# A change to a kernel

A Trainium2 kernel in raw Bass. Each change is traced through the code before it is run; then its result is given, and at the end why.

## The inputs

From the reference program:

~~~python
kernel_name = 'mk_gnn_preln_d1_gnn_r16_8da1f6'
~~~

The reference program's inputs, by name, type and shape:

~~~text
x: float32 [6250, 64]
src: int32 [206250]
dst: int32 [206250]
edge_attr_64: float32 [206250, 64]
L0_gnn_enc_node_w: float32 [64, 64]
L0_gnn_enc_node_b: float32 [64]
L0_gnn_enc_edge_w: float32 [64, 64]
L0_gnn_enc_edge_b: float32 [64]
L0_gnn_ln_g: float32 [4, 64]
L0_gnn_ln_b: float32 [4, 64]
L0_gnn_mlp1_w: float32 [4, 64, 128]
L0_gnn_mlp1_b: float32 [4, 128]
L0_gnn_mlp_ln_g: float32 [4, 128]
L0_gnn_mlp_ln_b: float32 [4, 128]
L0_gnn_mlp2_w: float32 [4, 128, 64]
L0_gnn_mlp2_b: float32 [4, 64]
L0_gnn_t: float32 [4]
~~~

## The kernel

This version passes the check below. Parts that the changes do not touch are left out, as marked.

~~~python
import concourse.bass as bass
from concourse import mybir
from contextlib import ExitStack
N_NODES = 6250
N_EDGES = 206250
C = 64
BANK = 512
C2 = 2 * C
LAYERS = 4
P = 128
STREAMS = 4
LANES = 32
N = 256
W = 2 * N
BLOCKS = N // LANES
CHUNKS = 202
PAIRS = CHUNKS // 2
N2 = 2 * N
W2 = 2 * W
QUADS = CHUNKS // 4
SLOT_PAIRS = (QUADS + 1, QUADS)
assert CHUNKS % 4 == 2
QUARTER = CHUNKS * N
# ... lines 24 to 30 stand in the diff
GROUPS = TILES // GROUP
assert GROUPS * GROUP == TILES
WIDTHS = (4, 7, 7, 7, 7, 7, 6, 4)
NODE_GROUPS = len(WIDTHS)
FIRST = tuple(sum(WIDTHS[:i]) for i in range(NODE_GROUPS))
assert sum(WIDTHS) == TILES and max(WIDTHS) <= GROUP
FIND = 512
FIND_BLOCKS = EDGE_ROWS // FIND
SEEK = TILES + 2
assert FIND_BLOCKS * FIND == EDGE_ROWS
PIECES = 6
TARGETS = 3
EMPTY_ROW = EDGE_ROWS
# ... lines 44 to 49 stand in the diff
def build_program(nc, x, src, dst, dst_blocks, few, ids, attr, enc_w, edge_w, w1, w2, rows, columns, final_row, consts, out):
    f32, bf16, i32 = mybir.dt.float32, mybir.dt.bfloat16, mybir.dt.int32
    ALU = mybir.AluOpType
    ACT = mybir.ActivationFunctionType
    AXIS = mybir.AxisListType
    ds = bass.ds
# ... lines 56 to 80 stand in the diff
        w1_s = sb("w1_s", [C + 1, C2])
        w2_s = sb("w2_s", [C2, C + 2])
        rows_s = sb("rows_s", [P, 3 * C])
# ... lines 84 to 95 left out
        dst_i = sb("dst_i", [P, COLS + 1], i32)
        resets_s = sb("resets_s", [P, COLS], bf16)
        few_i = sb("few_i", [P, FIND_BLOCKS - 1 + PIECES], i32)
# ... lines 99 to 101 left out
        ids_i = sb("ids_i", [P, 3], i32)
        ids_f = sb("ids_f", [P, 3])
        seek = sb("seek", [P, SEEK])
        found = sb("found", [P, 2, SEEK])
        block_i = sb("block_i", [P, SEEK], i32)
        find_tmp = sb("find_tmp", [P, 10, SEEK])
# ... lines 108 to 126 stand in the diff
        arena = sb("arena", [P, TILES * C2])
        ends = arena[:, :].rearrange("p (t w) -> p t w", t=TILES)
        found_rows = [arena[:, 2048 + FIND * i:2048 + FIND * i + FIND].bitcast(i32) for i in range(GROUP)]
        x_s = sb("x_s", [P, TILES * C])
        h = sb("h", [P, TILES * C])
        tab = sb("tab", [P, TILES * C])
# ... lines 133 to 150 left out
        head_parts = sb("head_parts", [HEADS, 4])
        head_m = sb("head_m", [HEADS, 2])
# ... lines 153 to 158 left out
        psum = ctx.enter_context(nc.psum_tensor("psum", [P, 8 * BANK], f32))
        logit = [psum[:, BANK * s:BANK * s + W] for s in range(2)]
        weight = [psum[:, BANK * (2 + s):BANK * (2 + s) + W] for s in range(2)]
        wmsg = psum[:, 4 * BANK:4 * BANK + W]
# ... lines 163 to 165 left out
        heads_ps = psum[0:TARGETS, 4 * BANK + 6 * P:4 * BANK + 6 * P + 2 * HEADS]
# ... lines 167 to 193 left out
        reset_in = [sem(f"reset_in{s}") for s in range(2)]
        product_done = sem("product_done")
        product_copied = sem("product_copied")
        product_out = [sem(f"product_out{u}") for u in range(2)]
        turn_done = sem("turn_done")
        summed = sem("summed")
        message_done = sem("message_done")
        logit_done = sem("logit_done")
        scanned = sem("scanned")
        diff_done = sem("diff_done")
        relu_done = sem("relu_done")
        exps_done = sem("exps_done")
        weighted = sem("weighted")
# ... lines 207 to 214 stand in the diff
        counted = sem("counted")
        shifted = sem("shifted")
        end_steps = sem("end_steps")
# ... lines 218 to 224 stand in the diff
        head_done = sem("head_done")
        tail_ps = sem("tail_ps")
        merge_steps = sem("merge_steps")
# ... lines 228 to 256 left out
        pool_passed = sem("pool_passed")
# ... lines 258 to 261 left out
        def wait(eng, s, count):
            if not (isinstance(count, int) and count <= 0):
                eng.wait_ge(s, count)
        def hold(eng, passed, s, count):
            if not (isinstance(count, int) and count <= 0):
                eng.wait_ge(s, count)
                eng.sem_inc(passed, 1)
        def chunk_quads(eng, layer, body, tail=2):
# ... lines 270 to 276 left out
        def pair_quads(eng, layer, body, tail):
            for u in range(2):
                body(layer * CHUNKS + 2 * u, u, 0, u)
            with eng.Fori(1, (PAIRS - tail) // 2) as j:
                for u in range(2):
                    body(layer * CHUNKS + 4 * j + 2 * u, 2 * j + u, j, u)
            for m in range(PAIRS - tail, PAIRS):
# ... lines 284 to 288 left out
        def halves(columns):
            return columns.rearrange("p (q w) -> p q w", q=2)
        def pairs_before(layer, j, u):
            return SLOT_PAIRS[u] * layer + j
        def table_stores(layer):
            return 16 * (GROUPS + NODE_GROUPS * layer)
        def all_layers(eng, body):
            body(0)
            with eng.Fori(1, LAYERS) as layer:
# ... lines 298 to 301 left out
        def _(sp):
            def load_params(layer):
                sp.dma_start(w1_s[:, :], w1[layer]).then_inc(params_in, 16)
                sp.dma_start(w2_s[:, :], w2[layer]).then_inc(params_in, 16)
                sp.dma_start(rows_s[:, :], rows[layer]).then_inc(params_in, 16)
# ... lines 307 to 320 stand in the diff
            sp.dma_start(few_i[:, :], few.to_broadcast([P, FIND_BLOCKS - 1 + PIECES])).then_inc(seek_in, 16)
            sp.dma_start(ids_i[:, :], ids).then_inc(seek_in, 16)
            sp.dma_start(cst[:, :], consts).then_inc(const_in, 16)
            sp.dma_start(x_s[:, :], x).then_inc(x_in, 16)
            sp.dma_start(encw_s[:, :], enc_w).then_inc(const_in, 16)
            sp.dma_start(dst_i[:, :], dst).then_inc(dst_in, 16)
            sp.dma_start(columns_s[:, :], columns).then_inc(const_in, 16)
            sp.dma_start(final_s[:, :], final_row).then_inc(const_in, 16)
# ... lines 329 to 351 stand in the diff
                    sp.wait_ge(rows_ready, n + 2)
                    sp.dma_start(state_v[m], rows_out[u][:, :]).then_inc(rows_stored[u], 16)
                def pair(n, m, j, u):
# ... lines 355 to 373 stand in the diff
                        store_rows(n, m, u)
                pair_quads(sp, layer, pair, tail=LEAD + 2 if isinstance(layer, int) else 3)
                sp.wait_ge(merged_ready, layer + 1)
# ... lines 377 to 381 left out
            layer_body(0)
            with sp.Fori(1, LAYERS) as layer:
                load_params(layer)
# ... lines 385 to 391 stand in the diff
            sp.dma_start(out, arena[:, 0:TILES * C]).then_inc(out_stored, 16)
            sp.wait_ge(out_stored, 16)
# ... lines 394 to 401 stand in the diff
        @block.gpsimd
        def _(pool):
            for t in range(SEEK):
                hold(pool, pool_passed, block_found, t // GROUP + 1)
                hold(pool, pool_passed, counted, t - GROUP + 1)
                pool.indirect_dma_start(
                    found_rows[t % GROUP], None, dst_blocks,
                    bass.IndirectOffsetOnAxis(ap=block_i[:, t:t + 1], axis=0)).then_inc(block_in[t % GROUP], 16)
            def layer_body(layer):
                hold(pool, pool_passed, table_out, table_stores(layer))
                def chunk(n, k, j, i, last):
# ... lines 413 to 419 stand in the diff
                        pool.indirect_dma_start(
                            gathered[u][:, at:at + C], None, table,
# ... lines 422 to 436 stand in the diff
                    pool.indirect_dma_start(
                        head_rows[:, C2 * i:C2 * i + C2], None, state[0:EDGE_ROWS, :],
                        bass.IndirectOffsetOnAxis(ap=head_row_i[0:TARGETS, i:i + 1], axis=0)).then_inc(heads_in, 16)
                hold(pool, pool_passed, empty_out, 16)
                if isinstance(layer, int):
                    pool.wait_ge(end_ready, 1)
                hold(pool, pool_passed, merged_stored, 16 * (layer + 1))
                for i in range(NODE_GROUPS):
                    for tile in range(FIRST[i], FIRST[i] + WIDTHS[i]):
                        pool.indirect_dma_start(
                            ends[:, tile, :], None, state,
                            bass.IndirectOffsetOnAxis(ap=end_i[:, tile:tile + 1], axis=0)).then_inc(ends_part[i], 16)
            all_layers(pool, layer_body)
        @block.tensor
        def _(pe):
            def products(n, j, u, st):
                if st == 0:
                    pe.wait_ge(attr_in[u], 16 * (j + 1))
                wait(pe, product_copied, n)
                for q in range(2):
                    for half in range(2):
                        at, col = N2 * half + N * st, P * (2 * q + half)
                        last = pe.matmul(made_ps[:, N * q:N * q + N], edgew_s[:, col:col + P], attr_s[u][:, at:at + N],
# ... lines 460 to 464 left out
            with pe.Fori(0, GROUPS) as g:
                hold(pe, pe_passed, enc["pre"], g + 1)
# ... lines 467 to 477 left out
            for i in range(2):
                pe.matmul(small_ps[:, TILES * i:TILES * i + TILES], down, found[:, i, 0:TILES], start=True, stop=False,
                          skip_group_check=True)
                last = pe.matmul(small_ps[:, TILES * i + 1:TILES * i + TILES], wrap, found[:, i, 0:TILES - 1], start=False,
# ... lines 482 to 484 left out
            def layer_body(layer):
                pe.wait_ge(mix_ready, layer + 1)
                hold(pe, pe_passed, params_in, 48 * (layer + 1))
                pe.matmul(small_ps[0:C + 1, 0:C2], mix[:, :], w1_s[:, :], start=True, stop=True).then_inc(mixed, 1)
                if isinstance(layer, int):
# ... lines 490 to 514 left out
                def hidden(i):
                    n = layer * NODE_GROUPS + i
                    pe.wait_ge(preT_copied, n + 1)
                    wait(pe, norm_ready, n)
# ... lines 519 to 529 left out
                def conv(i):
                    n = layer * NODE_GROUPS + i
                    pe.wait_ge(normT_ready, n + 1)
                    wait(pe, h_added, n)
# ... lines 534 to 547 left out
        def _(act):
            def copy_products(u, st):
                act.activation(made_s[u][:, W * st:W * st + W], made_ps, ACT.Copy).then_inc(product_copied, 1)
# ... lines 551 to 563 left out
            def encode_tail(g, last):
# ... lines 565 to 567 left out
                act.activation(preT[0:C, :], preT_ps[0:C, :], ACT.Copy).then_inc(enc["Tcopy"], 1)
# ... lines 569 to 571 left out
                act.activation(tab[:, ds(g * GROUP * C, GROUP * C)], conv_ps, ACT.Copy).then_inc(enc["z"], 1)
# ... lines 573 to 578 left out
            for u in range(2):
                act.activation(idx_s[u][:, :], idx_all[:, 2 * BLOCKS * u:2 * BLOCKS * u + 2 * BLOCKS], ACT.Copy).then_inc(idx_ready, 1)
            for n in range(4, 6):
                act.wait_ge(product_done, n + 1)
                act.wait_ge(product_out[0], 16)
                copy_products(0, n % 2)
            def layer_body(layer):
                def copy_idx(m, u):
                    act.activation(idx_s[u][:, :], idx_all[:, ds(m * 2 * BLOCKS, 2 * BLOCKS)], ACT.Copy).then_inc(idx_ready, 1)
# ... lines 588 to 610 stand in the diff
                    act.activation(decay[s][:, :], decay[s][:, :], ACT.Exp, scale=-1.0)
                    act.activation(weight[s], weight[s], ACT.Exp, scale=-1.0).then_inc(exps_done, 1)
                    if s == 1:
                        following = 2 * j + u + 2
                        copy_idx(u if isinstance(j, int) and following >= PAIRS else following, u)
                    if isinstance(layer, int) and (not isinstance(k, int) or k + 2 * LEAD < CHUNKS):
                        if s == 0:
                            act.wait_ge(product_out[1 - u], 16 * (j + 1 + u))
                        act.wait_ge(product_done, n + 2 * LEAD + 1)
# ... lines 620 to 624 left out
                def copy_pre(i):
                    n = layer * NODE_GROUPS + i
                    act.wait_ge(preT_done, n + 1)
                    wait(act, hid_done, n)
                    act.activation(preT[0:C, 0:WIDTHS[i] * P], preT_ps[0:C, 0:WIDTHS[i] * P], ACT.Copy).then_inc(preT_copied, 1)
# ... lines 630 to 639 left out
                def scale_hidden(i):
                    n = layer * NODE_GROUPS + i
                    act.wait_ge(rstd1_done, n + 1)
                    wait(act, normT_done, n)
                    for j in range(WIDTHS[i]):
                        last = act.activation(norm[:, C2 * j:C2 * j + C2], hid_ps[:, C2 * j:C2 * j + C2], ACT.Copy,
                                              scale=rstd1[:, j:j + 1])
                    last.then_inc(norm_ready, 1)
                def relu_norm(i):
                    n = layer * NODE_GROUPS + i
                    act.wait_ge(normT_done, n + 1)
                    wait(act, conv_done, n)
# ... lines 652 to 670 left out
        def _(v):
            v.memset(eps_ln[:, :], EPS_LN)
            v.memset(preT[C:C + 1, :], 1.0)
# ... lines 674 to 679 stand in the diff
            v.tensor_copy(ids_f[:, :], ids_i[:, :]).then_inc(seek_steps, 1)
            v.wait_ge(const_in, 80)
            v.tensor_copy(seek[:, 0:TILES], node_ids)
            v.wait_ge(seek_steps, 1)
            v.tensor_tensor(seek[:, TILES:SEEK], ids_f[:, 0:2], seek_off, ALU.add).then_inc(seek_steps, 1)
# ... lines 685 to 687 left out
            v.tensor_tensor(piece_bias[:, 4:6], piece_bias[:, 4:6], head_tmp[:, 0, :], ALU.mult).then_inc(seek_steps, 1)
            v.wait_ge(seek_steps, 5)
            v.tensor_scalar(piece_bias[:, :], piece_bias[:, :], BIG, -BIG, ALU.mult, ALU.add).then_inc(seek_steps, 1)
# ... lines 691 to 699 left out
            def count_in_blocks(group):
                for t in group:
                    v.wait_ge(block_in[t % GROUP], 16 * (t // GROUP + 1))
                    wait(v, counted, t - 1)
# ... lines 704 to 707 left out
            def mark_resets():
# ... lines 709 to 714 left out
                v.tensor_scalar(resets_s[:, :], apart, -BIG, None, ALU.mult).then_inc(resets_made, 1)
# ... lines 716 to 719 left out
            for g in range(GROUPS):
                for i in range(GROUP):
                    at = (g * GROUP + i) * C
                    last = v.bn_stats(stats[:, 6 * i:6 * i + 6], x_s[:, at:at + C])
# ... lines 724 to 730 left out
                wait(v, enc["pre"], g)
                v.reciprocal(rstd[:, :], dev[:, :]).then_inc(enc["rstd"], 1)
                v.wait_ge(enc["rstd"], g + 1)
                v.scalar_tensor_tensor(shift[:, :], means(moments), -1.0, rstd[:, :], ALU.mult,
                                       ALU.mult).then_inc(enc["shift"], 1)
# ... lines 736 to 738 left out
            v.tensor_tensor(x_s[:, :].rearrange("p (t c) -> p t c", c=C), x_s[:, :].rearrange("p (t c) -> p t c", c=C),
                            final_s[:, :].unsqueeze(1).to_broadcast([P, TILES, C]), ALU.add)
            q1, q2, q3 = (float(QUARTER * i) for i in range(1, 4))
# ... lines 742 to 746 left out
            upto, first, last_in, first_in, odd, even_at, odd_at, row, part, has = (find_tmp[:, i, 0:TILES] for i in range(10))
            v.scalar_tensor_tensor(upto_all, found[:, 0, :], float(FIND), found[:, 1, :], ALU.mult, ALU.add).then_inc(end_steps, 1)
            v.wait_ge(end_steps, 1)
            at, sign, off, low, lane = (head_tmp[:, i, :] for i in range(5))
            v.tensor_scalar(at, upto_all[:, TILES:SEEK], q1, q3, ALU.max, ALU.min).then_inc(end_steps, 1)
            v.wait_ge(end_steps, 2)
            v.tensor_tensor(at, at, head_sign, ALU.mult).then_inc(end_steps, 1)
            v.wait_ge(end_steps, 3)
            v.tensor_tensor(at, at, head_off, ALU.add).then_inc(end_steps, 1)
            v.wait_ge(end_steps, 4)
            at_i, pair_i, low_i, lane_i, block_at = (head_place[:, i, :] for i in range(5))
            v.tensor_copy(at_i, at).then_inc(end_steps, 1)
            v.wait_ge(end_steps, 5)
            v.tensor_scalar(pair_i, at_i, 9, None, ALU.logical_shift_right)
            v.tensor_scalar(low_i, at_i, N2 - 1, None, ALU.bitwise_and)
            v.tensor_scalar(lane_i, at_i, LANES - 1, None, ALU.bitwise_and)
            v.tensor_scalar(block_at, at_i, 5, 2 * BLOCKS - 1, ALU.logical_shift_right, ALU.bitwise_and).then_inc(end_steps, 1)
            v.wait_ge(end_steps, 6)
            v.tensor_copy(at, pair_i)
            v.tensor_copy(low, low_i)
# ... lines 767 to 779 stand in the diff
            v.wait_ge(shifted, 1)
            v.tensor_copy(has, small_ps[:, TILES:2 * TILES]).then_inc(end_steps, 1)
            v.wait_ge(end_steps, 11)
            v.scalar_tensor_tensor(first, small_ps[:, 0:TILES], float(FIND), has, ALU.mult, ALU.add)
# ... lines 784 to 787 left out
            v.tensor_scalar(first_in, first, q1, None, ALU.is_ge)
            v.tensor_tensor(has, upto, first, ALU.is_gt).then_inc(end_steps, 1)
# ... lines 790 to 792 left out
            v.scalar_tensor_tensor(first_in, first, q2, first_in, ALU.is_ge, ALU.add).then_inc(end_steps, 1)
            v.wait_ge(end_steps, 14)
            v.scalar_tensor_tensor(first_in, first, q3, first_in, ALU.is_ge, ALU.add)
            v.scalar_tensor_tensor(even_at, last_in, -float(QUARTER), upto, ALU.mult, ALU.add)
            v.scalar_tensor_tensor(odd_at, last_in, float(QUARTER), first, ALU.mult, ALU.subtract).then_inc(end_steps, 1)
# ... lines 798 to 800 left out
            v.scalar_tensor_tensor(odd_at, odd_at, float(QUARTER), odd, ALU.add, ALU.mult).then_inc(end_steps, 1)
# ... lines 802 to 804 left out
            at_i, pair_i, lane_i, block_at = (place[:, i, 0:TILES] for i in range(4))
# ... lines 806 to 808 left out
            v.tensor_scalar(lane_i, at_i, LANES - 1, None, ALU.bitwise_and)
# ... lines 810 to 815 left out
            v.scalar_tensor_tensor(row, odd, float(STREAMS * N2 // N2), last_in, ALU.mult, ALU.add)
            v.scalar_tensor_tensor(even_at, odd_at, float(2 * BLOCKS), even_at, ALU.mult, ALU.add)
            v.tensor_tensor(part, first_in, last_in, ALU.is_ge).then_inc(end_steps, 1)
            v.wait_ge(end_steps, 22)
            v.scalar_tensor_tensor(row, row, float(N2), even_at, ALU.mult, ALU.add)
            v.tensor_tensor(odd, first_in, last_in, ALU.is_lt).then_inc(end_steps, 1)
            v.wait_ge(end_steps, 23)
            v.tensor_tensor(row, row, part, ALU.mult)
            v.scalar_tensor_tensor(odd, first_in, float(MERGED_ROW), odd, ALU.add, ALU.mult).then_inc(end_steps, 1)
            v.wait_ge(end_steps, 24)
            v.tensor_tensor(row, row, odd, ALU.add).then_inc(end_steps, 1)
            v.wait_ge(end_steps, 25)
            v.scalar_tensor_tensor(row, row, -float(EMPTY_ROW), has, ALU.add, ALU.mult).then_inc(end_steps, 1)
# ... lines 829 to 836 stand in the diff
                v.tensor_tensor(bias_col[:, :], columns_s[:, ds(layer * 6, 2)], columns_s[:, ds(layer * 6 + 2, 2)],
                                ALU.add).then_inc(columns_ready, 1)
                hold(v, dve_passed, columns_ready, layer + 1)
                v.tensor_scalar(mix[0:C, C:C + 1], columns_s[0:C, ds(layer * 6 + 5, 1)], EPS_MSG, None, ALU.add).then_inc(mix_ready, 1)
                hold(v, dve_passed, params_in, 48 * (layer + 1))
                v.tensor_scalar(neg_beta[:, :], beta_row, -1.0, None, ALU.mult)
                v.tensor_scalar(mean_junk[:, 0:C], w2_s[:, 0:C], -1.0 / C, 0.0, ALU.mult, ALU.add, accum_out=neg_means[:, 0:1])
                v.tensor_scalar(mean_junk[:, C:C2], b2_row, -1.0 / C, 0.0, ALU.mult, ALU.add,
                                accum_out=neg_means[:, 1:2]).then_inc(prepare_steps, 1)
                hold(v, dve_passed, prepare_steps, steps + 1)
                v.tensor_scalar(w2c_s[:, :], w2_s[:, 0:C], neg_means[:, 0:1], None, ALU.add)
                v.tensor_scalar(b2c_row[:, :], b2_row, neg_means[:, 1:2], None, ALU.add)
                hold(v, dve_passed, mixed, layer + 1)
                v.tensor_scalar(mean_junk[0:C + 1, :], small_ps[0:C + 1, 0:C2], -1.0 / C2, 0.0, ALU.mult, ALU.add,
                                accum_out=neg_means[0:C + 1, 2:3]).then_inc(prepare_steps, 1)
# ... lines 852 to 862 stand in the diff
                    s, u, st = i % 2, i // 2, i % 2
                    if st == 0:
                        v.wait_ge(edges_in[u], 16 * (pairs_before(layer, j, u) + 1))
                    v.wait_ge(turn_done, n + 1)
                    v.tensor_tensor(turned[s], turned[s], edges[u][:, W * st:W * st + W], ALU.add).then_inc(summed, 1)
# ... lines 868 to 899 stand in the diff
                                             run[1 - s][:, N * q + N - 1:N * q + N], ALU.mult, ALU.add)
                    v.wait_ge(weighted, n + 1)
                    for q in range(2):
                        last = v.tensor_tensor_scan(run[s][:, W + N * q:W + N * q + N], decay[s][:, N * q:N * q + N],
                                                    wmsg[:, N * q:N * q + N], run[1 - s][:, W + N * q + N - 1:W + N * q + N],
                                                    ALU.mult, ALU.add)
                    last.then_inc(accumulated, 1)
                def turn_sums(n, j, i):
                    s, u, st = i % 2, i // 2, i % 2
                    v.wait_ge(accumulated, n + 1)
                    if st == 0:
                        wait(v, rows_stored[u], 16 * pairs_before(layer, j, u))
                    v.transpose(rows_out[u][:, 2 * W * st:2 * W * st + 2 * W].rearrange("p (b x c) -> p x b c", x=4, c=LANES),
                                run[s][:, :]).then_inc(rows_ready, 1)
                def chunk(n, k, j, i, last):
                    early = isinstance(k, int) and k < 2
# ... lines 916 to 920 left out
                        add_products(*following)
                    differences(n, i, last)
# ... lines 923 to 932 stand in the diff
                chunk_quads(v, layer, chunk)
                sums_end = run[1][:, :].rearrange("p (x w) -> p x w", w=N)[:, :, N - 1]
                v.tensor_copy(tails[:, 2:6], sums_end).then_inc(tail_ready, 1)
                hv = h[:, :].rearrange("p (t c) -> p t c", c=C)
                v.tensor_tensor(hv, hv, b2c_row[:, :].unsqueeze(1).to_broadcast([P, TILES, C]), ALU.add).then_inc(b2_added, 1)
                hold(v, dve_passed, heads_in, 96 * (layer + 1))
                v.scalar_tensor_tensor(head_m[:, :], head_parts[:, 0:2], t_col[0:HEADS, :], head_parts[:, 2:4], ALU.mult,
                                       ALU.max).then_inc(head_done, 1)
                v.wait_ge(tail_ps, layer + 1)
                def by_piece(columns):
                    return columns.rearrange("p (q g c) -> p g q c", q=2, c=LANES)
                def split(columns):
                    return columns.rearrange("p (g q c) -> p g q c", q=2, c=LANES)
                full = 4 * C
                v.tensor_tensor(split(merge_arg[:, 0:full]), by_piece(tails_ps[:, 0:2 * P]),
                                piece_bias[0:TARGETS, 0:4].unsqueeze(2).unsqueeze(3).to_broadcast([TARGETS, 4, 2, LANES]), ALU.add)
                v.tensor_tensor(split(merge_arg[:, full:6 * C]), by_piece(heads_ps),
                                piece_bias[0:TARGETS, 4:6].unsqueeze(2).unsqueeze(3).to_broadcast([TARGETS, 2, 2, LANES]),
# ... lines 951 to 955 left out
                v.tensor_tensor(pieces, pieces, merge_max[:, :].unsqueeze(1).to_broadcast([TARGETS, PIECES, C]),
                                ALU.subtract).then_inc(merge_args, 1)
                v.wait_ge(merge_exps, layer + 1)
                for i in range(2):
                    v.tensor_tensor(split(merge_sum[:, PIECES * C * i:PIECES * C * i + full]),
                                    by_piece(tails_ps[:, 2 * P * (i + 1):2 * P * (i + 2)]), split(merge_arg[:, 0:full]), ALU.mult)
                last = v.tensor_tensor(merge_sum[:, :].rearrange("p (x k c) -> p x k c", x=2, c=C)[:, :, 4:6, :],
                                       head_rows[:, :].rearrange("p (k x c) -> p x k c", x=2, c=C),
                                       pieces[:, 4:6, :].unsqueeze(1).to_broadcast([TARGETS, 2, 2, C]), ALU.mult)
# ... lines 965 to 969 left out
                hold(v, dve_passed, gamma_ready, layer + 1)
                hold(v, dve_passed, b2_added, layer + 1)
                def aggregate(i):
                    n, w = layer * NODE_GROUPS + i, WIDTHS[i]
                    hold(v, dve_passed, ends_part[i], 16 * w * (layer + 1))
# ... lines 975 to 978 left out
                    v.tensor_tensor(q, rows[:, :, C:C2], q, ALU.mult).then_inc(quot_steps, 1)
                    v.wait_ge(quot_steps, 2 * n + 2)
                    wait(v, preT_done, n - 1)
                    v.tensor_tensor(pre[i % 2][:, 0:w * C], quot_ps[:, 0:w * C], tab[:, tiles(i, C)], ALU.add).then_inc(pre_ready, 1)
                def invert_hidden(i):
                    n, w = layer * NODE_GROUPS + i, WIDTHS[i]
                    hold(v, dve_passed, dev1_ready, n + 1)
                    v.reciprocal(rstd1[:, 0:w], dev1[:, 0:w]).then_inc(rstd1_done, 1)
                def add_conv(i):
# ... lines 988 to 991 left out
                    for j in range(w):
                        at = C * (FIRST[i] + j)
# ... lines 994 to 999 left out
                def next_table(i):
# ... lines 1001 to 1004 left out
                    for j in range(w):
                        at = C * (FIRST[i] + j)
# ... lines 1007 to 1010 left out
                    v.tensor_tensor(tab[:, tiles(i, C)].rearrange("p (t c) -> p t c", c=C),
                                    quot_ps[:, 0:w * C].rearrange("p (t c) -> p t c", c=C),
                                    neg_beta[:, :].unsqueeze(1).to_broadcast([P, w, C]), ALU.max).then_inc(tab_ready, 1)
# ... lines 1014 to 1023 left out
            v.wait_ge(tab_ready, NODE_GROUPS * LAYERS)
            v.tensor_tensor(arena[:, 0:TILES * C], tab[:, :], x_s[:, :], ALU.add).then_inc(out_ready, 1)
def kernel(**inputs):
    import numpy as np
# ... lines 1028 to 1030 left out
    def arr(name):
        return np.asarray(inputs[name])
    pad_nodes, pad_edges = TILES * P - N_NODES, EDGE_ROWS - N_EDGES
    x = np.concatenate([arr("x"), np.zeros((pad_nodes, C), np.float32)])
    src = np.concatenate([arr("src"), np.zeros(pad_edges, np.int32)])
    dst = np.concatenate([arr("dst"), np.full(pad_edges, N_NODES, np.int32)])
    attr = np.concatenate([arr("edge_attr_64"), np.zeros((pad_edges, C), np.float32)])
    streams = lambda a: np.stack([q if i % 2 == 0 else q[::-1] for i, q in enumerate(np.split(a, STREAMS))])
    at = [QUARTER * i for i in range(STREAMS)]
    pieces = dst[[at[1] - 1, at[1], at[3] - 1, at[3], at[2] - 1, at[2]]]
    few = np.concatenate([dst[FIND - 1:-FIND:FIND], pieces])[None]
    ids = np.zeros((P, 3), np.int32)
    ids[:, 0:2] = dst[at[2]]
    ids[:LANES, 0] = dst[at[2] - 1]
    ids[:TARGETS, 2] = dst[[at[1] - 1, at[2], at[3]]]
    dst_blocks = dst.reshape(FIND_BLOCKS, FIND)
    src, dst, attr = streams(src), streams(dst), streams(attr)
    stream_end = np.full((STREAMS, 1), -1, np.int32)
    windows = np.lib.stride_tricks.sliding_window_view(np.concatenate([dst, stream_end], axis=1), COLS + 1, axis=1)
    g = {k[len("L0_gnn_"):]: arr(k) for k in inputs if k.startswith("L0_gnn_")}
    wide = lambda a: np.broadcast_to(a[..., None, :], a.shape[:-1] + (P, a.shape[-1]))
    edge_w = np.zeros((2, C, 2, 2, STREAMS, LANES), np.float32)
    for i in range(2):
        for pair in range(2):
            edge_w[i, :, :, pair, 2 * pair + i, :] = g["enc_edge_w"].reshape(C, 2, LANES)
    lane = np.arange(P)
    first_head = lane < LANES
    both = lambda a, b: np.stack([a, b], axis=1)
    full = lambda value: np.full(P, value)
    wrap = np.zeros((P, P))
    wrap[P - 1, 0] = 1
    consts = np.concatenate([
        np.eye(P), np.eye(P, k=1), wrap, lane[:, None] + P * np.arange(TILES)[None],
# ... lines 1064 to 1071 stand in the diff
    on_lanes = lambda a: np.tile(a.reshape(LAYERS, 2, LANES), (1, 1, STREAMS))
    on_channels = np.concatenate([incoming_beta, np.zeros((LAYERS, P - C), np.float32)], axis=1)
    columns = np.concatenate([
        on_lanes(incoming_beta), on_lanes(per_layer(g["enc_edge_b"])), wide(g["t"][:, None])[:, None, :, 0], on_channels[:, None]], axis=1)
    data = {
        "x": x.reshape(TILES, P, C).transpose(1, 0, 2).reshape(P, TILES * C),
        "src": src.reshape(STREAMS, CHUNKS, BLOCKS, LANES).transpose(0, 3, 1, 2).reshape(P, CHUNKS * BLOCKS),
# ... lines 1079 to 1082 left out
        "attr": attr.reshape(2, 2, PAIRS, N2, C).transpose(2, 1, 4, 0, 3).reshape(PAIRS, P, W2),
        "enc_w": np.concatenate([g["enc_node_w"], g["enc_node_b"][None]]),
        "edge_w": edge_w.reshape(P, 4 * P),
        "w1": np.concatenate([g["mlp1_w"], g["mlp1_b"][:, None]], axis=1),
        "w2": np.concatenate([g["mlp2_w"], g["mlp_ln_g"][:, :, None], g["mlp_ln_b"][:, :, None]], axis=2),
        "rows": np.concatenate([wide(following(g["ln_g"])), wide(following(g["ln_b"])), wide(g["mlp2_b"])], axis=2),
        "columns": columns.reshape(6 * LAYERS, P).T,
# ... lines 1090 to 1092 left out
    data = {f"in_{k}": np.ascontiguousarray(a) for k, a in data.items()}
    nc = bacc.Bacc("TRN2", target_bir_lowering=False, num_devices=1)
    args = [nc.dram_tensor(k, a.shape, _mybir.dt.from_np(a.dtype), kind="ExternalInput").ap() for k, a in data.items()]
    out = nc.dram_tensor("out_nodes", (P, TILES * C), _mybir.dt.float32, kind="ExternalOutput").ap()
    build_program(nc, *args, out)
    result = run_bass_kernel_spmd(nc, [data], core_ids=[0]).results[0]["out_nodes"]
    return result.reshape(P, TILES, C).transpose(1, 0, 2).reshape(TILES * P, C)[:N_NODES]
~~~

## The check

Each version is built for the chip and then run in the instruction-level simulator with its race detector on. The run must end, and the outputs must be finite and agree with the reference within bounds. A version can fail by a data race, a semaphore race, a deadlock, NaN or inf, wrong values, a read of memory that it has not written, or a refusal by the build. The simulator fills memory that was never written with NaN and refuses most reads of bytes that still belong to an earlier tile. The race detector takes semaphore waits and drains, with what follows from them, as order. Queue order serves between TensorE's matmuls and transposes, except in the row-tile case below; on another engine it does not order a compute instruction's write after an earlier compute instruction's read, whatever the distance. It also counts as data races, when nothing orders them, two engines on one PSUM bank and 32-partition quadrant, reads included; two matmuls from different row tiles of one tiling mode into one bank and quadrant; and two Pool instructions in which different Q7 cores both read or both write the same 16 partitions, the cores being counted from each operand's start partition. A wait on an engine's compute instruction covers its earlier compute instructions. Most reads of SBUF or PSUM bytes last written under another tensor's name are refused, padding included.

## Change 1, to the kernel above

~~~diff
--- before.py
+++ after.py
@@ -24,7 +24,9 @@
 EDGE_ROWS = STREAMS * QUARTER
 COLS = EDGE_ROWS // P
 assert COLS * P == EDGE_ROWS and EDGE_ROWS >= N_EDGES
-RING = 4 * N + 1
+RUN = N2 + 1
+TRACK = 4 * RUN
+EDGE_COLS = W2 + N2 // 2
 LEAD = 3
 TILES = -(-N_NODES // P)
 GROUP = 7
@@ -44,6 +46,8 @@
 MERGED_ROW = EDGE_ROWS + 1
 STATE_ROWS = MERGED_ROW + TARGETS
 HEADS = 2 * LANES
+TRACK_PARTS = 4
+TRACK_ROWS = HEADS // TRACK_PARTS
 EPS_MSG = 1e-7
 EPS_LN = 1e-5
 BIG = 1e38
@@ -56,25 +60,24 @@
     table = nc.dram_tensor("node_table", (TILES * P, C), f32, kind="Internal").ap()
     state = nc.dram_tensor("edge_state", (STATE_ROWS, C2), f32, kind="Internal").ap()
     resets = nc.dram_tensor("resets", (P, COLS), bf16, kind="Internal").ap()
-    edge_rows = nc.dram_tensor("edge_rows", (PAIRS, P, W2), f32, kind="Internal").ap()
-    head_msg = nc.dram_tensor("head_msg", (PAIRS * HEADS * W2, 1), f32, kind="Internal").ap()
-    head_max = nc.dram_tensor("head_max", (PAIRS * HEADS * W2, 1), f32, kind="Internal").ap()
+    edge_rows = nc.dram_tensor("edge_rows", (PAIRS, P, EDGE_COLS), f32, kind="Internal").ap()
+    tracks = nc.dram_tensor("tracks", (HEADS * PAIRS * TRACK, 1), f32, kind="Internal").ap()
     table_v = table.rearrange("(t p) c -> p t c", p=P)
     state_v = state[0:EDGE_ROWS, :].rearrange("(m p r) c -> m p (r c)", m=PAIRS, p=P)
     resets_v = resets.rearrange("(g q) n -> g (q n)", g=STREAMS).rearrange("g (m n) -> m g n", n=N2)
-    head_msg_v = head_msg.rearrange("(m p w) o -> m p (w o)", m=PAIRS, p=HEADS)
-    head_max_v = head_max.rearrange("(m p q w) o -> m p q (w o)", m=PAIRS, p=HEADS, q=2)
+    tracks_v = tracks.rearrange("(a m p w) o -> m a p (w o)", a=TRACK_PARTS, m=PAIRS, w=TRACK)
     ctx = ExitStack()
     with ctx:
         def sb(name, shape, dt=f32):
             return ctx.enter_context(nc.sbuf_tensor(name, shape, dt))
         def sem(name):
             return ctx.enter_context(nc.semaphore(name))
-        cst = sb("cst", [P, 3 * P + TILES + 10])
+        cst = sb("cst", [P, 3 * P + TILES + 12])
         ident, down, wrap = (cst[:, P * i:P * i + P] for i in range(3))
         node_ids = cst[:, 3 * P:3 * P + TILES]
-        seek_off, head_sign, head_off, head_base, head_row_base = (
-            cst[:, 3 * P + TILES + 2 * i:3 * P + TILES + 2 * i + 2] for i in range(5))
+        seek_off, head_sign, head_off, head_row_base = (
+            cst[:, 3 * P + TILES + 2 * i:3 * P + TILES + 2 * i + 2] for i in range(4))
+        head_base = cst[:, 3 * P + TILES + 8:3 * P + TILES + 12]
         encw_s = sb("encw_s", [C + 1, C])
         edgew_s = sb("edgew_s", [P, 4 * P])
         columns_s = sb("columns_s", [P, 6 * LAYERS])
@@ -108,19 +111,22 @@
         place = sb("place", [P, 4, SEEK], i32)
         end_i = sb("end_i", [P, TILES], i32)
         head_tmp = sb("head_tmp", [P, 5, 2])
+        head_at = sb("head_at", [P, 4])
         head_place = sb("head_place", [P, 5, 2], i32)
-        head_i = sb("head_i", [P, 2], i32)
+        head_i = sb("head_i", [P, 4], i32)
         head_row_i = sb("head_row_i", [P, 2], i32)
         piece_bias = sb("piece_bias", [P, PIECES])
         gathered = [sb(f"gathered{u}", [P, W2]) for u in range(2)]
-        edges = [sb(f"edges{u}", [P, W2]) for u in range(2)]
+        edges = [sb(f"edges{u}", [P, EDGE_COLS]) for u in range(2)]
         attr_s = [sb(f"attr_s{u}", [P, W2]) for u in range(2)]
-        made_s = [sb(f"made_s{u}", [P, W2]) for u in range(2)]
+        made_s = [sb(f"made_s{u}", [P, EDGE_COLS]) for u in range(2)]
+        made_resets = [made_s[u][:, W2:EDGE_COLS].bitcast(bf16) for u in range(2)]
         idx_all = sb("idx_all", [P, CHUNKS * BLOCKS], i32)
         idx_s = [sb(f"idx_s{u}", [P, 2 * BLOCKS], i32) for u in range(2)]
-        reset_s = [sb(f"reset_s{u}", [P, N2], bf16) for u in range(2)]
-        message = [sb(f"message{u}", [P, W2]) for u in range(2)]
-        maxima = sb("maxima", [P, 2 * RING])
+        reset_s = [edges[u][:, W2:EDGE_COLS].bitcast(bf16) for u in range(2)]
+        track = [sb(f"track{u}", [P, TRACK]) for u in range(2)]
+        message = [track[u][:, 0:2 * RUN] for u in range(2)]
+        maxima = [track[u][:, 2 * RUN:4 * RUN] for u in range(2)]
         decay = [sb(f"decay{s}", [P, W]) for s in range(2)]
         run = [sb(f"run{s}", [P, 2 * W]) for s in range(2)]
         rows_out = [sb(f"rows_out{u}", [P, 2 * 2 * W]) for u in range(2)]
@@ -207,8 +213,7 @@
         accumulated = sem("accumulated")
         rows_ready = sem("rows_ready")
         rows_stored = [sem(f"rows_stored{s}") for s in range(2)]
-        msg_stored = [sem(f"msg_stored{s}") for s in range(2)]
-        max_stored = [sem(f"max_stored{s}") for s in range(2)]
+        track_stored = [sem(f"track_stored{s}") for s in range(2)]
         seek_steps = sem("seek_steps")
         block_found = sem("block_found")
         block_in = [sem(f"block_in{i}") for i in range(GROUP)]
@@ -218,7 +223,6 @@
         end_ready = sem("end_ready")
         head_ready = sem("head_ready")
         carry_ready = sem("carry_ready")
-        carry_moved = sem("carry_moved")
         tail_steps = sem("tail_steps")
         tail_ready = sem("tail_ready")
         heads_in = sem("heads_in")
@@ -307,14 +311,15 @@
             def load_attr(m, u):
                 wait(sp, product_done, 2 * m - 2)
                 sp.dma_start(attr_s[u][:, :], attr[m]).then_inc(attr_in[u], 16)
-            def store_products(m, u):
+            def load_resets(m, u):
+                sp.dma_start(made_resets[u],
+                             resets_v[m].unsqueeze(1).to_broadcast([STREAMS, LANES, N2])).then_inc(reset_in[u], 16)
+            def store_products(m, j, u):
                 sp.wait_ge(product_copied, 2 * m + 2)
+                sp.wait_ge(reset_in[u], 16 * (j + 1))
                 sp.dma_start(edge_rows[m], made_s[u][:, :]).then_inc(product_out[u], 16)
             def load_edges(m, u):
                 sp.dma_start(edges[u][:, :], edge_rows[m]).then_inc(edges_in[u], 16)
-            def load_resets(m, u):
-                sp.dma_start(reset_s[u][:, :],
-                             resets_v[m].unsqueeze(1).to_broadcast([STREAMS, LANES, N2])).then_inc(reset_in[u], 16)
             sp.dma_start(edgew_s[:, :], edge_w).then_inc(const_in, 16)
             load_attr(0, 0)
             load_attr(1, 1)
@@ -329,23 +334,25 @@
             sp.dma_start(idx_all[:, :], src).then_inc(idx_in, 16)
             load_params(0)
             for u in range(2):
-                store_products(u, u)
                 load_attr(2 + u, u)
             sp.wait_ge(made, 1)
             sp.dma_start(state[EMPTY_ROW:EMPTY_ROW + 1, :], empty[:, :]).then_inc(empty_out, 16)
-            for u in range(2):
-                sp.wait_ge(product_out[u], 16)
-                load_edges(u, u)
             sp.wait_ge(resets_made, 1)
             sp.dma_start(resets, resets_s[:, :]).then_inc(resets_out, 16)
             sp.wait_ge(resets_out, 16)
             for u in range(2):
                 load_resets(u, u)
+            for u in range(2):
+                store_products(u, 0, u)
+            for u in range(2):
+                sp.wait_ge(product_out[u], 16)
+                load_edges(u, u)
+                load_resets(2 + u, u)
             with sp.Fori(0, GROUPS) as g:
                 sp.wait_ge(enc["z"], g + 1)
                 sp.dma_start(table_v[:, ds(g * GROUP, GROUP), :],
                              tab[:, ds(g * GROUP * C, GROUP * C)].rearrange("p (t c) -> p t c", c=C)).then_inc(table_out, 16)
-            store_products(2, 0)
+            store_products(2, 1, 0)
             load_attr(4, 0)
             def layer_body(layer):
                 def store_rows(n, m, u):
@@ -355,19 +362,17 @@
                     known = isinstance(j, int)
                     after = u if known and m + 2 >= PAIRS else m + 2
                     if isinstance(layer, int):
+                        if not known or m + 2 < PAIRS:
+                            sp.wait_ge(product_out[u], 16 * (j + 2))
+                        if not known or m + LEAD + 1 < PAIRS:
+                            load_resets(m + LEAD + 1, u)
                         if not known or m + LEAD < PAIRS:
-                            store_products(m + LEAD, 1 - u)
+                            store_products(m + LEAD, j + 1 + u, 1 - u)
                         if not known or m + LEAD + 2 < PAIRS:
                             load_attr(m + LEAD + 2, 1 - u)
-                    sp.wait_ge(summed, n + 2)
-                    if isinstance(layer, int) and not (known and m + 2 >= PAIRS):
-                        sp.wait_ge(product_out[u], 16 * (j + 2))
+                    sp.wait_ge(scanned, n + 2)
                     load_edges(after, u)
-                    sp.wait_ge(message_done, n + 2)
-                    sp.dma_start(head_msg_v[m], message[u][LANES:LANES + HEADS, :]).then_inc(msg_stored[u], 16)
-                    sp.wait_ge(scanned, n + 2)
-                    load_resets(after, u)
-                    sp.dma_start(head_max_v[m], halves(maxima[LANES:LANES + HEADS, :])[:, :, N2 * u:N2 * u + N2]).then_inc(max_stored[u], 16)
+                    sp.dma_start(tracks_v[m], track[u][LANES:LANES + HEADS, :]).then_inc(track_stored[u], 16)
                     if not (isinstance(m, int) and m == 0):
                         store_rows(n - 2, m - 1, 1 - u)
                     if isinstance(m, int) and m == PAIRS - 1:
@@ -385,7 +390,7 @@
                 layer_body(layer)
             for u in range(2):
                 sp.wait_ge(edges_in[u], 16 * (pairs_before(LAYERS, 0, u) + 1))
-                sp.wait_ge(reset_in[u], 16 * (pairs_before(LAYERS, 0, u) + 1))
+                sp.wait_ge(reset_in[u], 16 * SLOT_PAIRS[u])
                 sp.wait_ge(attr_in[u], 16 * SLOT_PAIRS[u])
                 sp.wait_ge(product_out[u], 16 * SLOT_PAIRS[u])
             sp.wait_ge(out_ready, 1)
@@ -394,8 +399,7 @@
             sp.wait_ge(table_out, table_stores(LAYERS))
             for u in range(2):
                 sp.wait_ge(rows_stored[u], 16 * SLOT_PAIRS[u] * LAYERS)
-                sp.wait_ge(msg_stored[u], 16 * SLOT_PAIRS[u] * LAYERS)
-                sp.wait_ge(max_stored[u], 16 * SLOT_PAIRS[u] * LAYERS)
+                sp.wait_ge(track_stored[u], 16 * SLOT_PAIRS[u] * LAYERS)
             sp.wait_ge(merged_stored, 16 * LAYERS)
             sp.wait_ge(empty_out, 16)
             sp.wait_ge(resets_out, 16)
@@ -413,7 +417,6 @@
                     u, st = i // 2, i % 2
                     if st == 0:
                         hold(pool, pool_passed, idx_ready, PAIRS * layer + (2 if isinstance(k, int) and k == 0 else 2 * j + u + 1))
-                        hold(pool, pool_passed, turn_done, n - 2)
                     for b in range(BLOCKS):
                         at = W * st + C * b
                         col = BLOCKS * st + b
@@ -422,15 +425,13 @@
                             bass.IndirectOffsetOnAxis(ap=idx_s[u][:, col:col + 1], axis=0)).then_inc(rows_in[i], 16)
                 chunk_quads(pool, layer, chunk)
                 for u in range(2):
-                    hold(pool, pool_passed, msg_stored[u], 16 * SLOT_PAIRS[u] * (layer + 1))
-                    hold(pool, pool_passed, max_stored[u], 16 * SLOT_PAIRS[u] * (layer + 1))
+                    hold(pool, pool_passed, track_stored[u], 16 * SLOT_PAIRS[u] * (layer + 1))
                 if isinstance(layer, int):
                     pool.wait_ge(head_ready, 1)
-                for i, values in enumerate((head_msg, head_max)):
-                    for q in range(2):
-                        pool.indirect_dma_start(
-                            head_parts[:, 2 * i + q:2 * i + q + 1], None, values,
-                            bass.IndirectOffsetOnAxis(ap=head_i[0:HEADS, q:q + 1], axis=0)).then_inc(heads_in, 16)
+                for i in range(4):
+                    pool.indirect_dma_start(
+                        head_parts[:, i:i + 1], None, tracks,
+                        bass.IndirectOffsetOnAxis(ap=head_i[0:HEADS, i:i + 1], axis=0)).then_inc(heads_in, 16)
                 for u in range(2):
                     hold(pool, pool_passed, rows_stored[u], 16 * SLOT_PAIRS[u] * (layer + 1))
                 for i in range(2):
@@ -588,23 +589,21 @@
                 def messages(n, j, i):
                     s, u, st = i % 2, i // 2, i % 2
                     act.wait_ge(summed, n + 1)
-                    wait(act, weighted, n - 3)
                     if st == 0:
-                        wait(act, msg_stored[u], 16 * pairs_before(layer, j, u))
+                        wait(act, track_stored[u], 16 * pairs_before(layer, j, u))
                     for q in range(2):
-                        at = N2 * q + N * st
+                        at = RUN * q + N * st
                         last = act.activation(message[u][:, at:at + N], turned[s][:, N * q:N * q + N], ACT.Relu,
                                               bias=bias_col[:, q:q + 1])
                     last.then_inc(message_done, 1)
                     act.wait_ge(message_done, n + 1)
-                    act.activation(halves(logit[s]), halves(message[u][:, :])[:, :, N * st:N * st + N], ACT.Copy,
+                    act.activation(halves(logit[s]), halves(message[u])[:, :, N * st:N * st + N], ACT.Copy,
                                    scale=t_col[:, :]).then_inc(logit_done, 1)
                 def chunk(n, k, j, i, last):
                     s, u = i % 2, i // 2
                     if not last:
                         messages(n + 1, j + 1 if i == 3 else j, (i + 1) % 4)
                     act.wait_ge(diff_done, n + 1)
-                    wait(act, accumulated, n - 1)
                     act.activation(decay[s][:, :], logit[s], ACT.Relu, scale=-1.0)
                     act.activation(weight[s], logit[s], ACT.Relu).then_inc(relu_done, 1)
                     act.wait_ge(relu_done, n + 1)
@@ -674,6 +673,8 @@
             v.memset(empty[:, 0:C], 1.0)
             v.memset(empty[:, C:C2], -EPS_MSG)
             v.memset(h[:, :], 0.0)
+            for u in range(2):
+                v.memset(track[u][:, :], 0.0)
             v.memset(run[1][:, :], 0.0).then_inc(made, 1)
             v.wait_ge(seek_in, 32)
             v.tensor_copy(few_f[:, :], few_i[:, :])
@@ -767,13 +768,13 @@
             v.tensor_copy(lane, lane_i)
             v.tensor_copy(off, block_at).then_inc(end_steps, 1)
             v.wait_ge(end_steps, 7)
-            v.scalar_tensor_tensor(sign, at[:, 0:1].to_broadcast([P, 2]), float(HEADS * W2), head_base, ALU.mult, ALU.add)
+            v.scalar_tensor_tensor(head_at[:, :], at[:, 0:1].to_broadcast([P, 4]), float(TRACK_ROWS * TRACK), head_base, ALU.mult, ALU.add)
             v.scalar_tensor_tensor(lane, lane, float(2 * BLOCKS), off, ALU.mult, ALU.add).then_inc(end_steps, 1)
             v.wait_ge(end_steps, 8)
-            v.tensor_tensor(sign, sign, low[:, 0:1].to_broadcast([P, 2]), ALU.add)
+            v.tensor_tensor(head_at[:, :], head_at[:, :], low[:, 0:1].to_broadcast([P, 4]), ALU.add)
             v.scalar_tensor_tensor(at, at, float(STREAMS * N2), lane, ALU.mult, ALU.add).then_inc(end_steps, 1)
             v.wait_ge(end_steps, 9)
-            v.tensor_copy(head_i[:, :], sign)
+            v.tensor_copy(head_i[:, :], head_at[:, :])
             v.tensor_tensor(at, at, head_row_base, ALU.add).then_inc(end_steps, 1)
             v.wait_ge(end_steps, 10)
             v.tensor_copy(head_row_i[:, :], at).then_inc(head_ready, 1)
@@ -829,8 +830,8 @@
             v.wait_ge(end_steps, 26)
             v.tensor_scalar(end_i[:, :], row, float(EMPTY_ROW), None, ALU.add).then_inc(end_ready, 1)
             def layer_body(layer):
-                v.memset(maxima[:, 0:1], -BIG)
-                v.memset(maxima[:, RING:RING + 1], -BIG).then_inc(carry_ready, 1)
+                v.memset(maxima[0][:, 0:1], -BIG)
+                v.memset(maxima[0][:, RUN:RUN + 1], -BIG).then_inc(carry_ready, 1)
                 hold(v, dve_passed, carry_ready, layer + 1)
                 steps = 2 * layer
                 v.tensor_scalar(t_col[:, :], columns_s[:, ds(layer * 6 + 4, 1)], 1.0, None, ALU.mult)
@@ -852,11 +853,9 @@
                 hold(v, dve_passed, prepare_steps, steps + 2)
                 v.tensor_scalar(w1c_s[:, :], small_ps[0:C + 1, 0:C2], neg_means[0:C + 1, 2:3], None, ALU.add).then_inc(weights_ready, 1)
                 hold(v, dve_passed, weights_ready, layer + 1)
-                ring = halves(maxima[:, :])
                 def turn_edges(n, j, i):
                     s, u, st = i % 2, i // 2, i % 2
                     v.wait_ge(rows_in[i], 16 * BLOCKS * (pairs_before(layer, j, u) + 1))
-                    wait(v, message_done, n - 1)
                     v.transpose(turned[s].rearrange("p (q b e) -> p b q e", q=2, e=LANES),
                                 gathered[u][:, W * st:W * st + W]).then_inc(turn_done, 1)
                 def add_products(n, j, i):
@@ -868,32 +867,31 @@
                 def run_maxima(n, j, i):
                     s, u, st = i % 2, i // 2, i % 2
                     v.wait_ge(logit_done, n + 1)
-                    if st == 0:
-                        v.wait_ge(reset_in[u], 16 * (pairs_before(layer, j, u) + 1))
-                    if i == 0 and not (isinstance(j, int) and j == 0):
-                        wait(v, max_stored[0], 16 * pairs_before(layer, j, 0))
-                        v.tensor_copy(ring[:, :, 0], ring[:, :, 4 * N]).then_inc(carry_moved, 1)
-                        v.wait_ge(carry_moved, QUADS * layer + j)
-                    elif i < 2:
-                        wait(v, max_stored[i], 16 * pairs_before(layer, j, i))
+                    carried = maxima[u] if st == 1 or (i == 0 and isinstance(j, int) and j == 0) else maxima[1 - u]
+                    carry_at = N if st == 1 else (0 if carried is maxima[u] else N2)
+                    if carried is not maxima[u]:
+                        v.tensor_copy(halves(maxima[u])[:, :, 0], halves(carried)[:, :, N2])
                     for q in range(2):
-                        at = RING * q + N * i
-                        last = v.tensor_tensor_scan(maxima[:, at + 1:at + 1 + N], logit[s][:, N * q:N * q + N],
-                                                    reset_s[u][:, N * st:N * st + N], maxima[:, at:at + 1], ALU.max, ALU.add)
+                        at = RUN * q + N * st + 1
+                        last = v.tensor_tensor_scan(maxima[u][:, at:at + N], logit[s][:, N * q:N * q + N],
+                                                    reset_s[u][:, N * st:N * st + N],
+                                                    carried[:, RUN * q + carry_at:RUN * q + carry_at + 1], ALU.max, ALU.add)
                     last.then_inc(scanned, 1)
                 def differences(n, i, last):
                     s = i % 2
-                    before = ring[:, :, N * i:N * i + N]
+                    u, st = i // 2, i % 2
+                    before = halves(maxima[u])[:, :, N * st:N * st + N]
                     v.wait_ge(scanned, n + 1)
                     if last:
                         v.tensor_tensor(tails[:, 0:2], halves(logit[s])[:, :, N - 1], before[:, :, N - 1], ALU.max).then_inc(tail_steps, 1)
                         v.wait_ge(tail_steps, layer + 1)
                     v.tensor_tensor(halves(logit[s]), before, halves(logit[s]), ALU.subtract).then_inc(diff_done, 1)
-                def run_sums(n, i):
+                def run_sums(n, i, first):
                     s, u, st = i % 2, i // 2, i % 2
                     v.wait_ge(exps_done, n + 1)
-                    wait(v, accumulated, n)
-                    v.tensor_tensor(halves(wmsg), halves(message[u][:, :])[:, :, N * st:N * st + N], halves(weight[s]),
+                    if first:
+                        wait(v, accumulated, n)
+                    v.tensor_tensor(halves(wmsg), halves(message[u])[:, :, N * st:N * st + N], halves(weight[s]),
                                     ALU.mult).then_inc(weighted, 1)
                     for q in range(2):
                         v.tensor_tensor_scan(run[s][:, N * q:N * q + N], decay[s][:, N * q:N * q + N], weight[s][:, N * q:N * q + N],
@@ -923,10 +921,10 @@
                     if not early:
                         turn_sums(n - 2, j if i >= 2 else j - 1, (i + 2) % 4)
                     if not (isinstance(k, int) and k == 0):
-                        run_sums(n - 1, (i + 3) % 4)
+                        run_sums(n - 1, (i + 3) % 4, early)
                     if last:
                         turn_sums(n - 1, j, i - 1)
-                        run_sums(n, i)
+                        run_sums(n, i, False)
                         turn_sums(n, j, i)
                 turn_edges(layer * CHUNKS, 0, 0)
                 add_products(layer * CHUNKS, 0, 0)
@@ -1064,8 +1062,9 @@
         both(-1.0 * first_head, full(0)),
         both(np.where(first_head, -1, 1), full(1)),
         both(np.where(first_head, at[2] - 1, -at[2] - 1), full(-at[2] - 1)),
-        both(lane * W2, lane * W2 + N2),
-        both(full(N2), full(2 * N2))], axis=1).astype(np.float32)
+        both(full(N2), full(2 * N2)),
+        (lane // TRACK_ROWS * PAIRS * TRACK_ROWS + lane % TRACK_ROWS)[:, None] * TRACK + RUN * np.arange(4)[None]],
+        axis=1).astype(np.float32)
     following = lambda a: np.roll(a, -1, axis=0)
     incoming_beta = np.concatenate([np.zeros((1, C), np.float32), g["ln_b"][1:]])
     per_layer = lambda a: np.broadcast_to(a, (LAYERS, C))
~~~

### Trace

1. The hunks, in order.
- Constants: `RUN` = 513, `TRACK` = 2052, `EDGE_COLS` = 1024 + 256 = 1280, `TRACK_ROWS` = 16.
- DRAM: `edge_rows` widens; `tracks` replaces `head_msg` and `head_max`; in SBUF, `cst` gains 2 columns, `head_base` has 4.
- SBUF: `edges` and `made_s` gain a bf16 reset tail; `track[u]` holds `message[u]` and `maxima[u]`; `head_at`, `head_i` have 4 columns.
- Semaphores: `track_stored` replaces two pairs; `carry_moved` goes.
- SP: `load_resets` fills `made_resets`; `store_products` waits on `reset_in`; prologue and `pair` are reordered.
- Pool: the `turn_done` hold goes; four gathers from `tracks`.
- ACT: the `weighted` and `accumulated` waits go.
- DVE: memsets of `track`; head indices; `message_done` wait removed; new carry copy; the `accumulated` wait only when `first`.
- Host: new `head_base` values.

2. SP prologue: is there a cycle? `store_products(u, 0, u)` now follows `resets_made`. `load_attr(2 + u, u)` waits `product_done` 2 and 4. In `products`, PE waits `product_copied` n, so `product_done` 4 needs three copies. Copies 0 to 3 fill both halves of `made_s[0]` and `made_s[1]`; the printed `product_out[0]` wait applies to n = 4, 5. ACT's first copies (lines 551 to 563) and most of `mark_resets` with its caller are left out. The printed part gives no cycle.

3. Slots of `load_resets` in `pair`. `LEAD` = 3. Pair p lives in slot p % 2. The prologue loads pairs 0, 1, 2, 3. At m = 0, u = 0, j = 0: wait `product_out[0]` 32, met by `store_products(2, 1, 0)`; load resets of pair 4 into slot 0; store pair 3 from slot 1 after `reset_in[1]` 32, met by the prologue. At m = 1, u = 1: `product_out[1]` 32 is pair 3's store; pair 5 goes to slot 1; pair 4 is stored after `reset_in[0]` 16·(0+1+1+1) = 48, three loads (0, 2, 4). Tail: loads run to m = 96 (pair 100); slot 0 gets 51 loads and slot 1 gets 50, equal to `SLOT_PAIRS` = (51, 50). Each load follows the completed store that read the tail, and SP waits for each load before the next on that semaphore. Counts agree.

4. `edges[u]` reload after `scanned` n + 2. That covers the scans of chunk n + 1 and the earlier DVE adds. `run_maxima` reads `reset_s` after `add_products` waited `edges_in` on DVE for that pair. The tail arrives under the `edges` name, from a `made_s` row written in full.

5. Removed Pool hold on `turn_done` n − 2. The gather for pair m now waits only `idx_ready` 2j + u + 1. The index copy for pair m is issued by ACT in chunk 2(m − 2) + 1, after `diff_done` of that chunk, which follows the transposes of both chunks of pair m − 2 on DVE. That chain protects `gathered[u]`.

6. Removed ACT waits. `messages(n)` waits `summed` n + 1; the add for chunk n is issued in DVE chunk n − 1, after `run_sums(n - 3)` in chunk n − 2 and `run_sums(n - 4)` before it. The reader of `message` from chunk n − 4 is covered. For `decay[s]`, `weight[s]` at chunk n: `diff_done` n + 1 comes from `differences(n)` in DVE chunk n, after `run_sums(n - 2)` in chunk n − 1. Covered through that wait.

7. Removed `message_done` n − 1 in `turn_edges(n)`. It overwrites `turned[s]`, read by `messages(n - 2)`. `run_maxima(n - 2)` waits `logit_done` n − 1, which follows those activations. The order inside `chunk` (lines 916 to 920) is left out; a lookahead of one chunk places that wait first.

8. `run_sums` without `accumulated` n. `run_sums(n - 1)` in chunk n follows `turn_sums(n - 2)`, which waits `accumulated` n − 1, the count the old wait asked for. In the last chunk `turn_sums(n - 1)` waits n before `run_sums(n)`. The early chunk keeps the wait.

9. The carry copy in `run_maxima`, st = 0, every pair but the first. The lines are `v.tensor_copy(halves(maxima[u])[:, :, 0], halves(carried)[:, :, N2])`, then two scans, `last.then_inc(scanned, 1)`. The read of column 512 of `maxima[1 - u]`: written by the scans of chunk n − 1; `differences(n - 1)` waits `scanned` n, and `logit_done` chains exist as well. The copy's output is read by `differences(n)` after `scanned` n + 1, which covers earlier DVE instructions. The scan does not read the copied column, it reads `carried` directly. For st = 1 the initial value is column 256, written by chunk n − 1's scan: is `scanned` n waited before? `differences(n - 1)` sits in chunk n − 1; the old code needed the same order, and whether `run_maxima(n)` is called before it is in the lines left out.

10. Writes into `maxima[u]` against the store of `track[u]`. DVE waits `logit_done` n + 1; ACT waited `track_stored[u]` 16·`pairs_before` at st = 0 before that. Ordered through ACT. The store waits `scanned` n + 2, implying `message_done` of both chunks through `logit_done`. The write to column 0 against `differences` of pair m − 2, a same-engine earlier read: `diff_done` was waited by ACT two chunks on, before `logit_done` n + 1. Ordered.

11. Layer-start memsets. `v.memset(maxima[0][:, 0:1], -BIG)` now writes `track[0]`. For layer ≥ 1 the last store of `track[0]` is pair 100 (slot 0). DVE holds on `heads_in` 96·(layer + 1); Pool issues those gathers after holding `track_stored`. Four plus two gathers give 96. Ordered. For layer 0, against `v.memset(track[0][:, :], 0.0)`: a same-engine write after write; `made` is incremented by the next memset and waited on SP, which then stores `resets` and `edges`, but DVE's layer memset precedes any `edges_in` wait. Many DVE self-waits lie between (`seek_steps`, `end_steps` 26), on later DVE instructions, and those cover the earlier memset.

12. The first pair's carry. Chunk 0: `carried` is `maxima[0]`, `carry_at` 0, the −BIG column. The last pair is m = 100, handled as tail with j = 50, u = 0; it carries from slot 1. Padding columns 512 and 1025 of `message` are zeroed once, so stores carry finite data.

13. Head indices. The index is pair·16·2052 + (lane//16·101·16 + lane%16)·2052 + 513·i + low. `tracks` is (a, m, p, w) with p = 16, which matches. For lanes below 64 it stays below 64·101·2052 = 13,264,128, under 2^24 = 16,777,216; the Trainium skill, "VectorE: DVE Perf Modes", states fp32 is exact below that. Lanes 64 and above exceed it but are not gathered. The old `head_max` stored ring columns N2·u onward, starting at the carry column; `maxima[u]` column 0 is the same value, so `low` selects alike.

14. The store's shapes: destination [4, 16, 2052], source [64, 2052], equal element counts in the same order. How the builder pairs differing dims, the Trainium skill does not say. SBUF growth: edges and made +4096 B, track 16416 B against 8192 + 8200, resets −2048, about +2.1 KiB; the total cannot be formed.

15. Weighing. No printed line gives a certain fault. Remaining risks are the removed waits whose cover depends on the unprinted call order, the later prologue store, and the DMA shape. The riskiest new access is the write to `maxima[u]` with no DVE wait on the store, closed by `wait(act, track_stored[u], ...)` and `v.wait_ge(logit_done, n + 1)`. The version is expected to pass.

Verdict before the run: it passes the check (chance of passing: 62 in 100).

### Result

The version passed the check. It also gave the right result on a Trainium2 chip.

## Why change 1 passed

A near version read memory that it had not written, or went out of bounds:

~~~text
RuntimeError: Attempt to read data for sbuf tensor track0 (id: 53) accessed memory that's partially uninitialized
~~~

From that version to this one:

~~~diff
--- before.py
+++ after.py
@@ -674,4 +674,6 @@
             v.memset(empty[:, C:C2], -EPS_MSG)
             v.memset(h[:, :], 0.0)
+            for u in range(2):
+                v.memset(track[u][:, :], 0.0)
             v.memset(run[1][:, :], 0.0).then_inc(made, 1)
             v.wait_ge(seek_in, 32)
~~~

The change packs `message[u]` and `maxima[u]` into `track[u]`: four runs of `RUN` = 513 columns, 2052 in all. One store reads the full width: `sp.dma_start(tracks_v[m], track[u][LANES:LANES + HEADS, :])`.

The two maxima runs are written in full: column 0 by the layer memset or the carry copy, columns 1 to 512 by the scans. The two message runs are not. With `at = RUN * q + N * st`, the activations fill columns 0 to 511 and 513 to 1024, so columns 512 and 1025 have no writer in the loop. The passing kernel had no such gap, because `message` was `W2` = 1024 columns, all written.

The added `v.memset(track[u][:, :], 0.0)` writes those two columns. The store waits on `scanned`, raised by a later DVE instruction, and by the check's rule that wait covers the memset.

The near version lacks the memsets. Its message shows the rule at work: most reads of partly unwritten SBUF memory are refused, this one of `track0` among them. It names `track0` but no instruction; the reader is likely the store of pair 0, which uses slot 0. The gathers add `low`, at most 511, to each run's base, so they never pick the padding. The near version on a chip: not run.

The trace in hindsight. The forecast was right. Step 12 decided it: "Padding columns 512 and 1025 of `message` are zeroed once". Step 15 ranked the `maxima[u]` write as riskiest instead, though the near version broke at the padding.

Step 11 is false in "stores `resets` and `edges`": SP stores `edge_rows` and loads `edges`; its conclusion stands. Step 13's "Lanes 64 and above exceed it" is too wide if read of 2^24: the indices of lanes 64 to 79 reach at most 16,580,158, below 16,777,216. Those lanes are not gathered, so that conclusion stands too.

Steps 2, 7 and 9 rested on left-out lines, as did the tail values j = 50, u = 0 in step 12. The pass settles those doubts for this build: no prologue cycle, no race reported from the removed waits, the store of 64 partitions into [4, 16, 2052] accepted, and SBUF space sufficient.

To carry over. When several buffers are merged into one SBUF tensor with a common padded stride and a DMA stores the full width, list the writer of every column, padding included. Each column needs a write under that tensor's name, ordered before the first store.
